# A change to a kernel

A Trainium2 kernel in raw Bass. Each change is traced through the code before it is run; then its result is given, and at the end why.

## The inputs

From the reference program:

~~~python
kernel_name = 'mk_gnn_preln_d4_gnn_r16_dd09b7'
~~~

The reference program's inputs, by name, type and shape:

~~~text
x: float32 [6250, 128]
src: int32 [106250]
dst: int32 [106250]
edge_type_500: int32 [106250]
L0_gnn_rel_emb: float32 [500, 128]
L0_gnn_W_neighbor: float32 [128, 128]
L0_gnn_loop_weight: float32 [128, 128]
L1_gnn_W_in: float32 [128, 256]
L1_gnn_b_in: float32 [256]
L1_gnn_router_W: float32 [3, 512, 8]
L1_gnn_router_b: float32 [3, 8]
L1_gnn_weak_W: float32 [3, 4, 256, 256]
L1_gnn_weak_b: float32 [3, 4, 256]
L1_gnn_strong_W1: float32 [3, 4, 256, 512]
L1_gnn_strong_b1: float32 [3, 4, 512]
L1_gnn_strong_W2: float32 [3, 4, 512, 256]
L1_gnn_strong_b2: float32 [3, 4, 256]
L1_gnn_conf_W: float32 [3, 256, 1]
L1_gnn_conf_b: float32 [3, 1]
L1_gnn_W_out: float32 [256, 128]
L1_gnn_b_out: float32 [128]
L2_gnn_W1: float32 [128, 128]
L2_gnn_b1: float32 [128]
L2_gnn_W2: float32 [128, 1]
L2_gnn_b2: float32 [1]
L2_gnn_W4: float32 [128, 128]
L2_gnn_b4: float32 [128]
L3_gnn_Wl: float32 [3, 128, 128]
L3_gnn_bl: float32 [3, 128]
L3_gnn_Wr: float32 [3, 128, 128]
~~~

## The kernel

This version passes the check below. Parts that the changes do not touch are left out, as marked.

~~~python
import concourse.bass as bass
from concourse import mybir
from contextlib import ExitStack, contextmanager
N = 6250
E = 106250
D = 128
H = 256
RELS = 500
NE = 8
NW = 4
P = 128
GROUP = 4
WIN = 64
RING = 16
HALF = RING // 2
GROUPS = RING // GROUP
TILES = -(-E // P)
STEPS = -(-TILES // RING)
ROW = GROUP * P
SETS = -(-E // (ROW * P))
TCOLS = SETS * P * GROUP
GCOLS = SETS * P
NB = -(-N // P) + 1
SPARE_BLOCK = NB - 1
NPAD = NB * P
SPARE = SPARE_BLOCK * P
# ... lines 27 to 33 left out
LANES = 3
# ... lines 35 to 41 left out
TYPE_COLS = 4 * TINY
# ... lines 43 to 47 left out
L2_EPS = 1e-12
LEAST = 1e-35
FP = mybir.dt.float32
# ... lines 51 to 56 stand in the diff
U32 = mybir.dt.uint32
ALU = mybir.AluOpType
ACT = mybir.ActivationFunctionType
# ... lines 60 to 70 left out
def turns(eng, first, end):
    yield from range(first, end)
class Chain:
    def __init__(self, eng, sem):
        self.eng, self.sem, self.n = eng, sem, 0
# ... lines 76 to 81 left out
        self.sem, self.names = sem, names.split()
# ... lines 83 to 89 left out
        self.eng, self.mine, self.i, self.next = eng, mine, i, 0
    def done(self, name, ins, wait=False):
# ... lines 92 to 101 left out
        self.eng.nop(nofuse=True)
def gnn_kernel(nc, t, out):
    ctx = ExitStack()
    with ctx:
        def sb(name, shape, dt=FP):
            return ctx.enter_context(nc.sbuf_tensor(name, shape, dt))
        def dram(name, shape, dt=FP):
            return nc.dram_tensor(name, shape, dt, kind="Internal").ap()
        bank = [ctx.enter_context(nc.semaphore(f"signal{k}")) for k in range(32)]
        gathered = [ctx.enter_context(nc.semaphore(f"gathered{k}")) for k in range(RING)]
# ... lines 112 to 114 left out
        def sbuf(name, shape, dt=FP):
            uses[0] += 1
            return nc.sbuf_tensor(f"{name}_{uses[0]}", shape, dt)
        def psum(name, shape):
            uses[0] += 1
            return nc.psum_tensor(f"{name}_{uses[0]}", shape, FP)
# ... lines 121 to 124 left out
        rows_yh = dram("rows_yh", [NPAD, YH])
# ... lines 126 to 135 left out
        acc = sb("acc", [P, 2, NPAD])
# ... lines 137 to 141 left out
        win = sb("win", [1, GCOLS], I32)
        more = sb("more", [1, 1], I32)
        step_block = sb("step_block", [1, STEPS], I32)
        tail_start = sb("tail_start", [1, 1], I32)
        iota_row0 = sb("iota_row0", [P, P])
        iota_row = sb("iota_row", [P, WIN])
        iota_col0 = sb("iota_col0", [P, 1])
        iota_col = sb("iota_col", [P, 1])
        ident = sb("ident", [P, P])
        ones = sb("ones", [P, P])
# ... lines 152 to 162 left out
        def setup():
            with ExitStack() as tmp:
                ip = tmp.enter_context(psum("setup_ps", [P, 8, 512]))
                stage = acc[:, :, :].rearrange("p a n -> p (a n)")
# ... lines 167 to 177 left out
                minr = part(STEPS, 1)
                endr = part(NB, 1)
                stepr = part(STEPS, 1)
# ... lines 181 to 190 left out
                with phase(nc, bank, "zeroed", "loaded", "filled", "pool_own", "consts", "own_s", "masked",
# ... lines 192 to 224 left out
                    def _(pool):
                        nc.gpsimd.memset(irow[0][:, cols:TCOLS], 0)
                        nc.gpsimd.memset(irow[2][:, cols:TCOLS], 0).then_inc(zeroed, 1)
                        nc.gpsimd.memset(ident[:, :], 0.0).then_inc(pool_own, 1)
# ... lines 229 to 252 left out
                    def _(dve):
# ... lines 254 to 279 left out
                        own(nc.vector.tensor_reduce(minr, basef[:, 0:STEPS * GROUPS].rearrange("o (s g) -> o s g", g=GROUPS),
                                                    AX.X, ALU.min))
                        own(nc.vector.tensor_tensor(touch, minr.unsqueeze(1).to_broadcast([1, NB, STEPS]),
                                                    endr.unsqueeze(2).to_broadcast([1, NB, STEPS]), ALU.is_le))
                        own(nc.vector.tensor_tensor(touch, touch, stepr.unsqueeze(1).to_broadcast([1, NB, STEPS]), ALU.mult))
# ... lines 285 to 288 left out
                        own(nc.vector.tensor_scalar(mayber, mayber, float(2 * STEPS), 1.0, ALU.mult, ALU.add))
                        own(nc.vector.tensor_scalar(timer, timer, mayber, None, ALU.add))
                        own(nc.vector.tensor_tensor(hit, timer.unsqueeze(1).to_broadcast([1, STEPS, NB]),
                                                    stepr.unsqueeze(2).to_broadcast([1, STEPS, NB]), ALU.is_equal))
# ... lines 293 to 295 left out
                        own(nc.vector.tensor_tensor(hit, hit, br.unsqueeze(1).to_broadcast([1, STEPS, NB]), ALU.mult))
# ... lines 297 to 299 left out
                    def _(pe):
# ... lines 301 to 303 left out
                        for k in range(3):
                            for a in range(SETS):
                                for q in range(GROUP):
                                    c = a * ROW + q * P
                                    nc.tensor.transpose(ip[:, SETS * k + a, q * P:(q + 1) * P], frow[k][:, c:c + P],
                                                        ident[:, :])
                        nc.tensor.transpose(ip[0:SETS, 6, 0:P], least, ident[:, :])
                        nc.tensor.transpose(ip[0:1, 7, 0:P], span, ident[:, :]).then_inc(transposed, 1)
        def first_norm():
            with ExitStack() as tmp:
                st = tmp.enter_context(sbuf("st", [P, NB, 6]))
                mean, var, rstd, shift = (tmp.enter_context(sbuf(f"c{k}", [P, NB]))[:, :] for k in range(4))
                acc_all = acc[:, :, :].rearrange("p a n -> p (a n)")
# ... lines 317 to 321 left out
                with phase(nc, bank, "own_s", "var_s", "root", "scaled", "h_done", "first", "second", "left", "third",
# ... lines 323 to 325 left out
                    def _(dve):
                        own = Chain(dve, own_s)
                        with dve.Fori(0, NB) as b:
                            nc.vector.bn_stats(st[:, bass.ds(b, 1), :], x_nodes[:, bass.ds(b, 1), :]).then_inc(own_s, 1)
                        dve.wait_ge(own_s, NB)
                        own.n = NB
                        m0, v0, m1, v1 = st[:, :, 1], st[:, :, 2], st[:, :, 4], st[:, :, 5]
# ... lines 333 to 352 left out
                    def _(act):
# ... lines 354 to 356 left out
                        for q in range(parts):
                            with act.Fori(q * per, (q + 1) * per) as b:
                                one = bass.ds(b, 1)
# ... lines 360 to 364 left out
                            nc.scalar.copy(cut[:, some, 0, :], h_nodes[:, some, :]).then_inc(first, 1)
                            act.wait_ge(left, q + 1)
                            nc.scalar.copy(cut[:, some, 1, :], r_nodes[:, some, :]).then_inc(second, 1)
# ... lines 368 to 379 left out
        def start_sums():
            with phase(nc, bank, "none") as (block, _sems):
                @block.vector
                def _(dve):
                    nc.vector.memset(acc[:, 0, :], 0.0)
                @block.gpsimd
                def _(pool):
                    nc.gpsimd.memset(acc[:, 1, :], 0.0)
        def first_round():
            with phase(nc, bank, "none") as (block, _sems):
                @block.vector
                def _(dve):
                    nc.vector.tensor_copy(win[0:1, :], win_base[0:1, :])
                    nc.vector.tensor_copy(iota_row[:, :], iota_row0[:, 0:WIN])
                    nc.vector.tensor_copy(iota_col[:, :], iota_col0[:, :])
        def next_round():
            with phase(nc, bank, "none") as (block, _sems):
                @block.vector
                def _(dve):
                    nc.vector.tensor_scalar(iota_row[:, :], iota_row[:, :], float(WIN), None, ALU.add)
                    nc.vector.tensor_scalar(iota_col[:, :], iota_col[:, :], float(WIN), None, ALU.add)
                    nc.vector.tensor_scalar(win[0:1, :], win[0:1, :], WIN, SPARE, ALU.add, ALU.min)
        def edge_pass(table, width, work, edge_net=None, prologue=None):
            first_round()
# ... lines 404 to 414 stand in the diff
                         "small_loaded", "large_loaded", "down_loaded"]
                if edge_net:
                    (w2, b2) = edge_net
                    onehot_t = tmp.enter_context(sbuf("onehot_t", [WIN, 2, HALF * P], B16))
                    relb = tmp.enter_context(sbuf("relb", [WIN, 2, HALF * P]))
                    ywin = tmp.enter_context(sbuf("ywin", [WIN, GROUPS, PARTS * D], B16))
                    hidden = tmp.enter_context(sbuf("hidden", [P, GROUP, D]))
                    dot = tmp.enter_context(sbuf("dot", [P, 2, GROUP]))
# ... lines 423 to 436 stand in the diff
                                per_tile(i, k)
                                for one in due:
                                    while one[1] <= k:
                                        one[1] = next(one[0], RING)
                            for w, _ in due:
                                assert next(w, None) is None, "all of a block's work has its place in the step"
                        def when_due(load):
                            return load if work.LATE and eng is not nc.sync else load()
                        def block_at(i):
                            return eng.value_load(step_block[0:1, bass.ds(i, 1)], min_val=0, max_val=SPARE_BLOCK)
                        if loop == "edges":
                            work.credits(eng)
                            step(0, [])
                            if work.LATE:
                                step(1, [work.part(eng, 0, when_due(lambda: block_at(1)), GROUPS + BANKS_FREE)])
                                for i in turns(eng, 2, STEPS):
                                    works = [work.late_part(eng, i - 2, block_at(i - 1) if eng is nc.sync else None, routed=True),
                                             work.part(eng, i - 1, when_due(lambda: block_at(i)), i * GROUPS + BANKS_FREE)]
                                    step(i, works[::-1] if eng is nc.sync else works)
                                for _ in work.late_part(eng, STEPS - 2, block_at(STEPS - 1) if eng is nc.sync else None):
                                    pass
                            else:
                                def full_step(i, per_tile):
                                    b = None if eng is nc.tensor else when_due(lambda: block_at(i))
                                    step(i, [work.part(eng, i - 1, b, i * GROUPS + BANKS_FREE)], per_tile)
                                for i in turns(eng, 1, STEPS - (1 if per_tile_last else 0)):
# ... lines 463 to 468 stand in the diff
                            work.credits(eng)
                            with eng.Fori(0, LAST + 1 - start) as i:
                                b = nc.s_assert_within(start + i, 0, LAST, skip_runtime_bounds_check_because="i ends at LAST")
                                for _ in work.part(eng, i, when_due(lambda: b), None):
                                    pass
                                if work.LATE:
                                    for _ in work.late_part(eng, i, b):
                                        pass
                    BANKS_FREE = 2
                    @block.gpsimd
                    def _(pool):
                        if loop != "edges":
                            return
                        for i in turns(pool, 0, STEPS):
                            for k in range(RING):
                                h, c = divmod(k, HALF)
                                if c == 0:
                                    pool.wait_ge(idx_ready, i * 2 + (h + 1))
# ... lines 487 to 493 stand in the diff
                    def _(act):
                        def load_rel(i, h):
                            act.wait_ge(onehot_ready, (i - 1) * 2 + (h + 1))
                            load_targets(i, h)
                        def load_targets(i, h):
                            act.dma_start(relb[:, h, :].rearrange("p (g j) -> p g j", j=ROW),
                                          rel_rows[bass.ds(i * GROUPS + h * 2, 2), :].unsqueeze(0).to_broadcast((WIN, 2, ROW))
                                          ).then_inc(sem[f"rel_loaded{h}"], 16)
                        def load_window(i, g):
# ... lines 503 to 508 stand in the diff
                        def tile(i, k):
                            g, q = divmod(k, GROUP)
                            if k % HALF == stage_at:
                                for j in range(k // HALF * HALF, (k // HALF + 1) * HALF):
                                    act.wait_ge(gathered[j], i * 16 + 16)
                                act.nop(nofuse=True)
                                stage(i, k // HALF, (i + 1) * RING + k // HALF * HALF)
                            if edge_net and q == 0:
                                if g % 2 == 0:
                                    load_rel(i + 1, g // 2)
                                load_window(i + (g + 2) // GROUPS, (g + 2) % GROUPS)
# ... lines 520 to 525 stand in the diff
                            if edge_net:
# ... lines 527 to 533 stand in the diff
                                act.wait_ge(sem[f"ywin_loaded{k}"], STEPS * 16 + 16)
                    @block.sync
                    def _(sp):
                        if prologue and loop == "edges":
                            prologue(sp, sem["small_loaded"], sem["large_loaded"], sem["down_loaded"])
                        over(sp, lambda i, k: None)
                    @block.vector
                    def _(dve):
                        def one_hots(i, h):
                            dve.wait_ge(tiles_done, i * RING + HALF * (h + 1))
                            cols = rel[:, bass.ds(i * RING + h * HALF, HALF)].unsqueeze(2).to_broadcast([P, HALF, WIN])
                            places = iota_row[:, :].unsqueeze(1).to_broadcast([P, HALF, WIN])
                            if edge_net:
                                dve.wait_ge(sem[f"rel_loaded{h}"], i * 16 + 16)
                                nc.vector.tensor_scalar(onehot_t[:, h, :], relb[:, h, :], iota_col[0:WIN, 0:1], None,
                                                        ALU.is_equal)
                            nc.vector.tensor_tensor(onehot[:, h, :, :], places, cols, ALU.is_equal).then_inc(onehot_ready, 1)
                        def dots(i, g):
                            n = i * (2 * GROUPS) + 2 * g
                            k = g * GROUP
                            dve.wait_ge(sem["z_done"], i * GROUPS + (g + 1))
                            nc.vector.tensor_tensor(hidden[:, :, :], zt[:, g % 2, :, :], ring[:, k:k + GROUP, 0:D],
# ... lines 556 to 564 left out
                        def tile(i, k, ahead=True):
                            g, q = divmod(k, GROUP)
                            if edge_net and q == 0:
                                dve.wait_ge(sem["weight_done"], i * GROUPS + (g + 1))
                                dve.wait_ge(tiles_done, i * RING + GROUP * (g + 3))
                                j = g * GROUP % HALF
                                nc.vector.tensor_tensor(onehot_w[:, g % 2, :, :], onehot[:, g // 2, j:j + GROUP, :],
                                                        weight[:, g % 2, :].unsqueeze(2).to_broadcast([P, GROUP, WIN]),
                                                        ALU.mult).then_inc(sem["weighted"], 1)
                            if q == 0 and g % 2 == 0:
                                one_hots(i + g // 2, 1 - g // 2)
                            if q < GROUP - 1:
# ... lines 577 to 600 stand in the diff
                    def _(pe):
                        def tile_sum(ap, lhs, rhs, first, last=False):
                            return nc.tensor.matmul(ap, lhs, rhs, start=first, stop=last, skip_group_check=True)
                        def hidden_net(i, k):
# ... lines 605 to 608 left out
                            if q == 0:
                                pe.wait_ge(sem[f"ywin_loaded{g}"], i * 16 + 16)
                            for c in range(PARTS):
                                last = nc.tensor.matmul(zt[:, g % 2, q, :], onehot_t[:, g // 2, (k % HALF) * P:(k % HALF + 1) * P],
# ... lines 613 to 632 stand in the diff
                            if k % HALF == 0:
                                pe.wait_ge(onehot_ready, i * 2 + (k // HALF + 1))
                            if q == 0:
                                pe.wait_ge(added, i * GROUPS + (g + 1))
                            burst = width == H
                            if burst and q < GROUP - 1:
                                return
                            for j in range(k - q if burst else k, k + 1):
                                pe.wait_ge(gathered[j], i * 16 + 16)
                                hot = onehot[:, g // 2, j % HALF, :]
                                for a in range(width // D):
                                    for c in range(PARTS):
                                        lo = c * width + a * D
                                        last = tile_sum(sums[:, g % 2, a * WIN:(a + 1) * WIN], ring[:, j, lo:lo + D],
                                                        hot, j % GROUP == 0 and a == 0 and c == 0, j % GROUP == GROUP - 1)
                            if q == GROUP - 1:
                                last.then_inc(tiles_done, GROUP)
                        if loop == "edges":
                            pe.sem_inc(tiles_done, RING)
                            if edge_net:
# ... lines 653 to 659 stand in the diff
                    with phase(nc, bank, *names, pool_dmas=gathered) as (block, sems):
                        programs(block, sems, "edges")
                    next_round()
                with phase(nc, bank, *names) as (block, sems):
# ... lines 664 to 669 stand in the diff
                self.act = Results(sem["act_result"], self.ACT)
                self.dve = Results(sem["dve_result"], self.DVE)
                self.pe2 = self.act2 = self.dve2 = None
# ... lines 673 to 687 left out
                    eng.sem_inc(self.sem["finished"], 1)
                    eng.sem_inc(self.sem["block_out"], 16)
            def part(self, eng, i, b, added):
# ... lines 691 to 696 stand in the diff
                for e, f in ((nc.tensor, self.late_pe), (nc.scalar, self.late_act), (nc.vector, self.late_dve),
                             (nc.sync, self.late_sp)):
                    if e is eng:
                        yield from (f(eng, Maker(eng, self.results(eng)[1], i), i, b, routed) if e is nc.tensor
# ... lines 701 to 709 left out
            def sums_ready(self, m, added):
                if added is not None:
                    m.eng.wait_ge(self.sem["added"], added)
# ... lines 713 to 729 left out
            def norm_dve(self, m, x, s, at):
                m.done("stats", nc.vector.bn_stats(s[:, 0:6], x), wait=True)
                m.eng.nop(nofuse=True)
                m.done("meanvar", nc.vector.bn_aggr(s[:, 6:8], s[:, 0:6]), wait=True)
                m.done("var_eps", nc.vector.tensor_scalar(s[:, 8:9], s[:, 7:8], LN_EPS, None, ALU.add))
                yield at
                m.need(self.act, "norm_root")
                m.done("rstd", nc.vector.reciprocal(s[:, 10:11], s[:, 9:10]), wait=True)
                m.done("shift", nc.vector.scalar_tensor_tensor(out=s[:, 11:12], in0=s[:, 6:7], scalar=-1.0,
                                                               in1=s[:, 10:11], op0=ALU.mult, op1=ALU.mult))
            def norm_act(self, m, x, s, h, at):
                m.need(self.dve, "var_eps")
                m.done("norm_root", nc.scalar.activation(s[:, 9:10], s[:, 8:9], ACT.Sqrt))
                yield at
                m.need(self.dve, "shift")
                m.done("h_row", nc.scalar.activation(h, x, ACT.Relu, bias=s[:, 11:12], scale=s[:, 10:11]))
        def rows_of(table, b, lo=0, hi=None):
            return table[bass.ds(b * P, P), lo:(hi or table.shape[1])]
        class Layer0(Work):
# ... lines 749 to 754 left out
            def buffers(self, tmp):
                s = {n: tmp.enter_context(sbuf(n, [P, w])) for n, w in
                     (("h", D), ("x", D), ("agg", P), ("deg", P), ("ht", P), ("rdeg", P), ("u", D), ("col", 4),
                      ("st", 12), ("h2", D), ("h2t", P), ("row", H), ("left", H))}
                s["cut"] = tmp.enter_context(sbuf("cut", [P, PARTS, H], B16))
                p = {n: tmp.enter_context(psum(n, [P, 512])) for n in ("pa", "pb", "pc")}
                return s, p
            def on_sp(self, sp, m, i, b, added):
# ... lines 763 to 765 left out
                self.stored(m, [(rdeg_dram[:, bass.ds(b * P, P)], s["rdeg"][:, :])])
# ... lines 767 to 773 left out
                yield RING
            def on_act(self, act, m, i, b, added):
                s, p = self.b
                blk = bass.ds(b * P, P)
                self.sums_ready(m, added)
                nc.scalar.copy(s["agg"][:, :], acc[:, 0, blk])
                m.done("sums_in", nc.scalar.copy(s["deg"][:, :], acc[:, 1, blk]), wait=True)
                m.apart()
                nc.scalar.copy(acc[:, 0, blk], zeros[:, :])
                m.done("cleared", nc.scalar.copy(acc[:, 1, blk], zeros[:, :]))
# ... lines 784 to 787 left out
                yield from self.norm_act(m, s["x"][:, :], s["st"], s["h2"][:, :], 8)
                yield 9
                m.need(self.pe, "h2_t")
                m.done("h2_t_sb", nc.scalar.copy(s["h2t"][:, :], p["pa"][:, 0:P]))
            def on_dve(self, dve, m, i, b, added):
# ... lines 793 to 796 left out
                m.done("deg_sb", nc.vector.tensor_copy(node_deg[:, bass.ds(b, 1)], p["pb"][:, P:P + 1]))
                m.done("deg1", nc.vector.tensor_scalar(col[:, 1:2], p["pb"][:, P:P + 1], 1.0, None, ALU.max), wait=True)
                m.done("rdeg", nc.vector.reciprocal(node_rdeg[:, bass.ds(b, 1)], col[:, 1:2]))
# ... lines 800 to 815 left out
                yield from self.norm_dve(m, s["x"][:, :], s["st"], 8)
# ... lines 817 to 839 left out
        class Layer1(Work):
# ... lines 841 to 1042 left out
            def late_pe(self, pe, m, i, b, routed):
# ... lines 1044 to 1057 left out
                for a in range(2):
                    ins = nc.tensor.transpose(p["misc"][:, a * P:(a + 1) * P], s["row"][:, a * P:(a + 1) * P], ident[:, :])
# ... lines 1060 to 1068 left out
                m.done("h2_t", nc.tensor.transpose(p["misc"][:, 0:P], s["hn"][:, :], ident[:, :]))
# ... lines 1070 to 1072 left out
            def late_sp(self, sp, m, i, b):
# ... lines 1074 to 1091 left out
                yield RING
# ... lines 1093 to 1096 left out
            def late_act(self, act, m, i, b):
# ... lines 1098 to 1102 left out
                m.done("row_t_sb", nc.scalar.copy(s["ht2"][:, :, :], p["misc"][:, 0:H].rearrange("p (a j) -> p a j", j=P)))
                yield 7
                m.need(self.dve2, "var_eps")
                m.done("norm_root", nc.scalar.activation(s["st"][:, 9:10], s["st"][:, 8:9], ACT.Sqrt))
                yield 9
                m.need(self.dve2, "shift")
                m.done("h_row", nc.scalar.activation(s["hn"][:, :], s["x"][:, :], ACT.Relu, bias=s["st"][:, 11:12],
                                                     scale=s["st"][:, 10:11]))
                yield 10
                m.need(self.pe2, "h2_t")
                m.done("h2_t_sb", nc.scalar.copy(s["hnt"][:, :], p["misc"][:, 0:P]))
            def late_dve(self, dve, m, i, b):
# ... lines 1115 to 1130 left out
                x, st = s["x"][:, :], s["st"]
                m.done("stats", nc.vector.bn_stats(st[:, 0:6], x), wait=True)
                dve.nop(nofuse=True)
                m.done("meanvar", nc.vector.bn_aggr(st[:, 6:8], st[:, 0:6]), wait=True)
                m.done("var_eps", nc.vector.tensor_scalar(st[:, 8:9], st[:, 7:8], LN_EPS, None, ALU.add))
                yield 8
                m.need(self.act2, "norm_root")
                m.done("rstd", nc.vector.reciprocal(st[:, 10:11], st[:, 9:10]), wait=True)
                m.done("shift", nc.vector.scalar_tensor_tensor(out=st[:, 11:12], in0=st[:, 6:7], scalar=-1.0,
                                                               in1=st[:, 10:11], op0=ALU.mult, op1=ALU.mult))
                yield 12
                m.need(self.pe2, "h2_w")
                dve.wait_ge(self.sem["block_out"], i * 48 + 16)
                m.done("next_y", nc.vector.tensor_copy(s["yh"][:, 0:D], p["misc"][:, 0:D]))
                m.done("y_b1", nc.vector.tensor_tensor(s["u"][:, :], p["misc"][:, 0:D], self.last["b1"], ALU.add), wait=True)
# ... lines 1146 to 1151 stand in the diff
            def __init__(self, w4, b4):
                self.w4, self.b4 = w4, b4
            def buffers(self, tmp):
                s = {n: tmp.enter_context(sbuf(n, [P, w])) for n, w in
                     (("h", D), ("x", D), ("agg", P), ("wsum", P), ("ht", P), ("u", D), ("v", D), ("col", 1),
                      ("st", 12), ("h2", D), ("left", D))}
                s["cut"] = tmp.enter_context(sbuf("cut", [P, PARTS, D], B16))
                p = {n: tmp.enter_context(psum(n, [P, 512])) for n in ("pa", "pb", "pc")}
                return s, p
            def on_sp(self, sp, m, i, b, added):
                s, _ = self.b
                self.loads(m, [(s["h"][:, :], rows_of(rows_yh, b, D, YH)), (s["x"][:, :], rows_of(x_rows, b))])
# ... lines 1164 to 1166 left out
                self.stored(m, [(rows_of(rows128[0], b), s["h2"][:, :])])
# ... lines 1168 to 1170 left out
                yield RING
            def on_act(self, act, m, i, b, added):
                s, _ = self.b
                blk = bass.ds(b * P, P)
                self.sums_ready(m, added)
                nc.scalar.copy(s["agg"][:, :], acc[:, 0, blk])
                m.done("sums_in", nc.scalar.copy(s["wsum"][0:1, :], acc[0:1, 1, blk]), wait=True)
# ... lines 1178 to 1218 stand in the diff
            stage = acc[:, :, :].rearrange("p a n -> p (a n)")
            src_i, dst_i, type_i = (stage[:, k * TCOLS:(k + 1) * TCOLS].bitcast(I32) for k in range(3))
            fine = TCOLS // FINE
            with ExitStack() as tmp:
                def part(name, shape, dt=FP):
# ... lines 1224 to 1234 left out
                ps = tmp.enter_context(psum("begin_ps", [P, 512]))
# ... lines 1236 to 1314 left out
        def first_layer(block_base, column_of, places, begin, embp, wn, wl, w_in, b_in):
# ... lines 1316 to 1319 left out
            sheets = [flat[:, 0:words].bitcast(F16).rearrange("p (s n) -> p s n", n=HALF_COLS),
                      acc[:, :, :].rearrange("p a n -> p (a n)")[:, 0:words].bitcast(F16).rearrange("p (s n) -> p s n", n=HALF_COLS)]
# ... lines 1322 to 1324 left out
            with ExitStack() as tmp:
                def part(name, shape, dt=FP):
                    return tmp.enter_context(sbuf(name, shape, dt))
                held = part("held", [P, HELD, BATCH, LANES, FIELDS])
                hot = part("hot", [P, 2, LANES, 5, TYPE_COLS], B16)
# ... lines 1330 to 1338 left out
                h2, h2t = h_in, ht
                spare = acc[:, :, :].rearrange("p a n -> p (a n)")[:, words:]
# ... lines 1341 to 1345 left out
                st, mv = part("st", [P, 4, 6]), part("mv", [P, 4, 2])
# ... lines 1347 to 1352 left out
                with phase(nc, bank, *names) as (block, sems):
# ... lines 1354 to 1371 left out
                    def _(sp):
                        def load_edges(b):
                            if b >= HELD:
                                sp.wait_ge(hot_done, BATCH * (b - HELD + 1))
                            for n in range(BATCH):
                                at = sp.value_load(begin[0:1, b * BATCH + n:b * BATCH + n + 1], min_val=0,
                                                   max_val=TCOLS * P - LANES * P)
# ... lines 1379 to 1534 left out
                    def _(pe):
# ... lines 1536 to 1630 left out
                        nc.tensor.matmul(deg_ps[:, 0:1], ones[:, :], total[:, :], start=True, stop=True).then_inc(sem["totalled"], 1)
# ... lines 1632 to 1700 left out
        def far_sums(table, tmp, relations=None):
            ring = tmp.enter_context(sbuf("far_ring", [P, GROUP, PARTS * D], B16))
            hot = tmp.enter_context(sbuf("far_hot", [P, GROUP, WIN], B16))
# ... lines 1704 to 1708 left out
            with ExitStack() as own:
                sums = own.enter_context(psum("far_ps", [P, 512]))
# ... lines 1711 to 1723 left out
                with nc.Fori(0, rounds):
                    with phase(nc, bank, "idx_ready", "hot_ready", "summed", "added", pool_dmas=gathered) as (block, sems):
                        idx_ready, hot_ready, summed, added = sems
# ... lines 1727 to 1729 left out
                        def _(act):
                            act.sem_inc(added, 1)
                            with act.Fori(0, steps(act)) as i:
                                act.wait_ge(added, i + 1)
# ... lines 1734 to 1736 left out
                                nc.scalar.copy(idx[:, 0, :], src_idx[:, bass.ds(i * GROUP, GROUP)]).then_inc(idx_ready, 1)
# ... lines 1738 to 1754 left out
                        def _(dve):
                            with dve.Fori(0, steps(dve)) as i:
                                dve.wait_ge(added, i + 1)
                                cols = rel[:, bass.ds(i * GROUP, GROUP)].unsqueeze(2).to_broadcast([P, GROUP, WIN])
                                places = iota_row[:, :].unsqueeze(1).to_broadcast([P, GROUP, WIN])
                                nc.vector.tensor_tensor(hot[:, :, :], places, cols, ALU.is_equal).then_inc(hot_ready, 1)
                                w = dve.value_load(win[0:1, bass.ds(i, 1)], min_val=0, max_val=SPARE)
                                dve.wait_ge(summed, i + 1)
                                nc.vector.tensor_tensor(acc[:, 0:two, bass.ds(w, WIN)], acc[:, 0:two, bass.ds(w, WIN)],
                                                        sums[:, 0:two * WIN].rearrange("p (a j) -> p a j", j=WIN),
                                                        ALU.add).then_inc(added, 1)
# ... lines 1766 to 1784 left out
        def blocks_again(work):
            with ExitStack() as tmp:
                bufs = work.buffers(tmp)
                names = ["added", "finished", "block_in", "block_out", "pe_result", "act_result", "dve_result"]
                with phase(nc, bank, *names) as (block, sems):
                    work.bind(dict(zip(names, sems)), bufs, False)
                    def over(eng):
                        start = eng.value_load(far[0:1, 2:3], min_val=0, max_val=SPARE_BLOCK)
                        work.credits(eng)
                        with eng.Fori(0, SPARE_BLOCK + 1 - start) as i:
                            b = nc.s_assert_within(start + i, 0, SPARE_BLOCK,
                                                   skip_runtime_bounds_check_because="i ends at SPARE_BLOCK")
                            for _ in work.part(eng, i, b, None):
                                pass
# ... lines 1799 to 1810 left out
        def dense_pass(l, w3, bufs):
# ... lines 1812 to 1822 left out
            with ExitStack() as tmp:
                ps = tmp.enter_context(psum("agg_ps", [P, 2, 512]))
                xt_ps, xw_ps, aw_ps, sq_ps = (tmp.enter_context(psum(n, [P, 512])) for n in ("xt_ps", "xw_ps", "aw_ps", "sq_ps"))
                with phase(nc, bank, *names) as (block, sems):
# ... lines 1827 to 1898 left out
                    def _(act):
                        for g in range(halves + 1):
# ... lines 1901 to 1908 left out
                            if g < halves:
                                act.wait_ge(sem["xt_done"], g + 1)
                                nb = len(blocks_of(g))
                                nc.scalar.copy(xt[:, 0:nb * P], xt_ps[:, 0:nb * P]).then_inc(sem["xt_in"], 1)
# ... lines 1913 to 1988 left out
        def dense_layers(lay, w3):
# ... lines 1990 to 2008 left out
            with phase(nc, bank, "stored") as (block, (stored,)):
# ... lines 2010 to 2013 left out
                def _(sp):
                    sp.dma_start(parts128[1][SPARE:NPAD, :], parts128[0][SPARE:NPAD, :]).then_inc(stored, 16)
# ... lines 2016 to 2210 left out
~~~

## The check

Each version is built for the chip and then run in the instruction-level simulator with its race detector on. The run must end, and the outputs must be finite and agree with the reference within bounds. A version can fail by a data race, a semaphore race, a deadlock, NaN or inf, wrong values, a read of memory that it has not written, or a refusal by the build. The simulator fills memory that was never written with NaN and refuses most reads of bytes that still belong to an earlier tile.

## Change 1, to the kernel above

~~~diff
--- before.py
+++ after.py
@@ -51,6 +51,7 @@
 F16 = mybir.dt.float16
 B16 = mybir.dt.bfloat16
 PARTS = 3
+LAST_GROUP = STEPS * GROUPS - 1
 YH = 2 * D
 FR = mybir.dt.float32r
 I32 = mybir.dt.int32
@@ -404,11 +405,11 @@
             n_sums = 2
             rounds = nc.values_load(more[0:1, 0:1], min_val=0, max_val=NPAD // WIN) + 1
             with ExitStack() as tmp:
-                ring = tmp.enter_context(sbuf("ring", [P, RING, YH], FP) if edge_net
+                ring = tmp.enter_context(sbuf("ring", [P, RING, YH + 1], FP) if edge_net
                                          else sbuf("ring", [P, RING, PARTS * width], B16))
                 onehot = tmp.enter_context(sbuf("onehot", [P, 2, HALF, WIN], FP if edge_net else B16))
                 idx = tmp.enter_context(sbuf("idx", [P, 2, HALF], I32))
-                sums = tmp.enter_context(psum("sums", [P, 2, 512]))
+                sums = tmp.enter_context(psum("sums", [P, 2, 256 if edge_net else 512]))
                 bufs = work.buffers(tmp)
                 names = ["idx_ready", "onehot_ready", "tiles_done", "added", "finished", "block_in", "late_in", "block_out",
                          "pe_result", "act_result", "dve_result", "pe_late", "act_late", "dve_late",
@@ -423,14 +424,16 @@
                     weight = tmp.enter_context(sbuf("weight", [P, 2, GROUP]))
                     onehot_w = tmp.enter_context(sbuf("onehot_w", [P, 2, GROUP, WIN]))
                     zt = tmp.enter_context(psum("zt", [P, 2, GROUP, P]))
+                    by_target = tmp.enter_context(psum("by_target", [WIN, 2, 512]))
+                    held_sums = tmp.enter_context(sbuf("held_sums", [WIN, 2, D + 1]))
                     names += ["rel_loaded0", "rel_loaded1", "z_done", "net_own", "dot_done", "weight_done",
-                              "weighted"] + [f"ywin_loaded{g}" for g in range(GROUPS)]
+                              "weighted", "copied", "turned"] + [f"ywin_loaded{g}" for g in range(GROUPS)]
                 def programs(block, sems, loop):
                     sem = dict(zip(names, sems))
                     tiles_done, added, finished = sem["tiles_done"], sem["added"], sem["finished"]
                     idx_ready, onehot_ready = sem["idx_ready"], sem["onehot_ready"]
                     work.bind(sem, bufs, loop == "edges")
-                    def over(eng, per_tile, per_tile_last=None):
+                    def over(eng, per_tile, per_tile_last=None, flush=None):
                         def step(i, works, per_tile=per_tile):
                             due = [[w, 0] for w in works]
                             for k in range(RING):
@@ -463,6 +466,8 @@
                                     full_step(i, per_tile)
                                 if per_tile_last:
                                     full_step(STEPS - 1, per_tile_last)
+                            if flush:
+                                flush()
                             work.leave(eng, STEPS - 1)
                         else:
                             start = eng.value_load(tail_start[0:1, 0:1], min_val=0, max_val=LAST)
@@ -487,7 +492,7 @@
                                 pool.wait_ge(tiles_done, i * RING + (k + 1))
                                 pool.nop(nofuse=True)
                                 nc.gpsimd.indirect_dma_start(
-                                    ring[:, k, :], None, table,
+                                    ring[:, k, 0:YH] if edge_net else ring[:, k, :], None, table,
                                     bass.IndirectOffsetOnAxis(ap=idx[:, h, c:c + 1].bitcast(U32), axis=0),
                                 ).then_inc(gathered[k], 16)
                     @block.scalar
@@ -503,6 +508,11 @@
                             w = act.value_load(win[0:1, bass.ds(i * GROUPS + g, 1)], min_val=0, max_val=SPARE)
                             act.wait_ge(tiles_done, i * RING + GROUP * (g + 1))
                             act.dma_start(ywin[:, g, :], parts_yb[bass.ds(w, WIN), :]).then_inc(sem[f"ywin_loaded{g}"], 16)
+                        def copy_sums(n):
+                            act.wait_ge(tiles_done, RING + GROUP * (n + 1))
+                            if n >= 2:
+                                act.wait_ge(sem["turned"], n - 1)
+                            nc.scalar.copy(held_sums[:, n % 2, :], by_target[:, n % 2, 0:D + 1]).then_inc(sem["copied"], 1)
                         def stage(i, h, col):
                             nc.scalar.copy(idx[:, h, :], src_idx[:, bass.ds(col, HALF)]).then_inc(idx_ready, 1)
                         stage_at = GROUP
@@ -520,6 +530,8 @@
                                 act.wait_ge(sem["dot_done"], i * GROUPS + (g + 1))
                                 nc.scalar.activation(weight[:, g % 2, :], dot[:, g % 2, :], ACT.Sigmoid,
                                                      bias=b2).then_inc(sem["weight_done"], 1)
+                            if edge_net and q == 1 and i * GROUPS + g >= 1:
+                                copy_sums(i * GROUPS + g - 1)
                         if loop == "edges":
                             for h in range(2):
                                 stage(0, h, h * HALF)
@@ -527,7 +539,7 @@
                                 for k in range(2):
                                     load_targets(0, k)
                                     load_window(0, k)
-                        over(act, tile)
+                        over(act, tile, flush=(lambda: copy_sums(LAST_GROUP)) if edge_net else None)
                         if edge_net and loop == "edges":
                             for k in range(2):
                                 act.wait_ge(sem[f"rel_loaded{k}"], STEPS * 16 + 16)
@@ -577,24 +589,33 @@
                                 return
                             if edge_net and (ahead or g < GROUPS - 1):
                                 dots(i + (g + 1) // GROUPS, (g + 1) % GROUPS)
+                            if edge_net:
+                                if i * GROUPS + g >= 1:
+                                    add_sums(i * GROUPS + g - 1)
+                                return
                             w = dve.value_load(win[0:1, bass.ds(i * GROUPS + g, 1)], min_val=0, max_val=SPARE)
                             dve.wait_ge(tiles_done, i * RING + (GROUP * (g + 1) + RING))
                             dve.wait_ge(added, i * GROUPS + (g + 2))
-                            if edge_net:
-                                nc.vector.tensor_tensor(acc[0:1, 1, bass.ds(w, WIN)], acc[0:1, 1, bass.ds(w, WIN)],
-                                                        sums[0:1, g % 2, WIN:2 * WIN], ALU.add)
-                            n = 1 if edge_net else n_sums
                             nc.vector.tensor_tensor(
-                                acc[:, 0:n, bass.ds(w, WIN)], acc[:, 0:n, bass.ds(w, WIN)],
-                                sums[:, g % 2, 0:n * WIN].rearrange("p (a j) -> p a j", j=WIN),
+                                acc[:, 0:n_sums, bass.ds(w, WIN)], acc[:, 0:n_sums, bass.ds(w, WIN)],
+                                sums[:, g % 2, 0:n_sums * WIN].rearrange("p (a j) -> p a j", j=WIN),
                                 ALU.add).then_inc(added, 1)
+                        def add_sums(n):
+                            w = dve.value_load(win[0:1, bass.ds(n, 1)], min_val=0, max_val=SPARE)
+                            dve.wait_ge(sem["turned"], n + 1)
+                            dve.wait_ge(added, n + 2)
+                            nc.vector.tensor_tensor(acc[0:1, 1, bass.ds(w, WIN)], acc[0:1, 1, bass.ds(w, WIN)],
+                                                    sums[0:1, n % 2, WIN:2 * WIN], ALU.add)
+                            nc.vector.tensor_tensor(acc[:, 0, bass.ds(w, WIN)], acc[:, 0, bass.ds(w, WIN)],
+                                                    sums[:, n % 2, 0:WIN], ALU.add).then_inc(added, 1)
                         if loop == "edges":
                             dve.sem_inc(added, 2)
                             one_hots(0, 0)
                         if edge_net:
                             if loop == "edges":
+                                nc.vector.memset(ring[:, :, YH:YH + 1], 1.0)
                                 dots(0, 0)
-                            over(dve, tile, lambda i, k: tile(i, k, ahead=False))
+                            over(dve, tile, lambda i, k: tile(i, k, ahead=False), lambda: add_sums(LAST_GROUP))
                         else:
                             over(dve, tile)
                     @block.tensor
@@ -613,20 +634,29 @@
                                                         ywin[:, g, c * D:(c + 1) * D], start=(c == 0), stop=(c == PARTS - 1))
                             if q == GROUP - 1:
                                 last.then_inc(sem["z_done"], 1)
+                        def turn_sums(n):
+                            pe.wait_ge(sem["copied"], n + 1)
+                            pe.wait_ge(added, n + 2)
+                            nc.tensor.transpose(sums[:, n % 2, 0:WIN], held_sums[:, n % 2, 0:D], ident[0:WIN, 0:WIN])
+                            nc.tensor.matmul(sums[0:1, n % 2, WIN:2 * WIN], held_sums[:, n % 2, D:D + 1], ident[0:WIN, 0:WIN],
+                                             start=True, stop=True).then_inc(sem["turned"], 1)
                         def net_tile(i, k, ahead=True):
                             g, q = divmod(k, GROUP)
                             if k + GROUP < RING:
                                 hidden_net(i, k + GROUP)
                             elif ahead:
                                 hidden_net(i + 1, k + GROUP - RING)
+                            n = i * GROUPS + g
+                            if q == 2 and n >= 1:
+                                turn_sums(n - 1)
                             if q < GROUP - 1:
                                 return
-                            pe.wait_ge(added, i * GROUPS + (g + 1))
-                            pe.wait_ge(sem["weighted"], i * GROUPS + (g + 1))
+                            if n >= 2:
+                                pe.wait_ge(sem["copied"], n - 1)
+                            pe.wait_ge(sem["weighted"], n + 1)
                             for j in range(GROUP):
-                                hot = onehot_w[:, g % 2, j, :]
-                                tile_sum(sums[:, g % 2, 0:WIN], ring[:, g * GROUP + j, D:YH], hot, j == 0)
-                                last = tile_sum(sums[0:1, g % 2, WIN:2 * WIN], ones[:, 0:1], hot, False, j == GROUP - 1)
+                                last = nc.tensor.matmul(by_target[:, g % 2, 0:D + 1], onehot_w[:, g % 2, j, :],
+                                                        ring[:, g * GROUP + j, D:YH + 1], start=(j == 0), stop=(j == GROUP - 1))
                             last.then_inc(tiles_done, GROUP)
                         def tile(i, k):
                             g, q = divmod(k, GROUP)
@@ -653,7 +683,7 @@
                                 for k in range(GROUP):
                                     hidden_net(0, k)
                         if edge_net:
-                            over(pe, net_tile, lambda i, k: net_tile(i, k, ahead=False))
+                            over(pe, net_tile, lambda i, k: net_tile(i, k, ahead=False), lambda: turn_sums(LAST_GROUP))
                         else:
                             over(pe, tile)
                 with nc.Fori(0, rounds):
@@ -664,6 +694,7 @@
                     programs(block, sems, "blocks")
         class Work:
             LATE = False
+            BEGIN = 0
             def bind(self, sem, bufs, in_pass):
                 self.sem, self.b, self.in_pass = sem, bufs, in_pass
                 self.pe = Results(sem["pe_result"], self.PE)
@@ -691,6 +722,7 @@
                 for e, f in ((nc.tensor, self.on_pe), (nc.scalar, self.on_act), (nc.vector, self.on_dve), (nc.sync, self.on_sp)):
                     if e is eng:
                         if not self.LATE:
+                            yield self.BEGIN
                             eng.wait_ge(self.sem["finished"], i + 1)
                         yield from f(eng, Maker(eng, self.results(eng)[0], i), i, b, added)
             def late_part(self, eng, i, b, routed=False):
@@ -1146,6 +1178,7 @@
                 self.cut_dve(m, s["u"][:, :], s["left"][:, 0:D], [s["cut"][:, c * D:(c + 1) * D] for c in range(PARTS)])
                 m.done("next_h", nc.vector.tensor_copy(s["yh"][:, D:H], s["hn"][:, :]))
         class Layer2(Work):
+            BEGIN = 4
             PE = "agg_t w_col h_t h_w4"
             ACT = "sums_in cleared norm_root h_row"
             DVE = "w_sb h_t_sb part0 part1 part2 new_x " + Work.NORM_DVE + Work.CUT
@@ -1178,41 +1211,41 @@
                 m.apart()
                 nc.scalar.copy(acc[:, 0, blk], zeros[:, :])
                 m.done("cleared", nc.scalar.copy(acc[0:1, 1, blk], zeros[0:1, :]))
-                yield 8
-                yield from self.norm_act(m, s["x"][:, :], s["st"], s["h2"][:, :], 10)
+                yield 10
+                yield from self.norm_act(m, s["x"][:, :], s["st"], s["h2"][:, :], 12)
             def on_dve(self, dve, m, i, b, added):
                 s, p = self.b
-                yield 2
+                yield 6
                 m.need(self.pe, "w_col")
                 m.done("w_sb", nc.vector.tensor_copy(s["col"][:, :], p["pb"][:, P:P + 1]))
-                yield 5
+                yield 7
                 m.need(self.pe, "h_t")
                 m.done("h_t_sb", nc.vector.tensor_copy(s["ht"][:, :], p["pa"][:, 0:P]))
                 self.loaded(m, 2)
                 m.need(self.dve, "w_sb")
                 m.done("part0", nc.vector.scalar_tensor_tensor(out=s["u"][:, :], in0=s["h"][:, :], scalar=s["col"][:, :],
                                                                in1=p["pb"][:, 0:P], op0=ALU.mult, op1=ALU.subtract))
-                yield 7
+                yield 9
                 m.need(self.pe, "h_w4")
                 m.done("part1", nc.vector.tensor_tensor(s["v"][:, :], p["pc"][:, 0:D], self.b4, ALU.add), wait=True)
                 m.done("part2", nc.vector.scalar_tensor_tensor(out=s["v"][:, :], in0=s["v"][:, :],
                                                                scalar=node_deg[:, bass.ds(b, 1)], in1=s["u"][:, :],
                                                                op0=ALU.mult, op1=ALU.add), wait=True)
                 m.done("new_x", nc.vector.tensor_tensor(s["x"][:, :], s["x"][:, :], s["v"][:, :], ALU.add), wait=True)
-                yield from self.norm_dve(m, s["x"][:, :], s["st"], 9)
-                yield 10
+                yield from self.norm_dve(m, s["x"][:, :], s["st"], 11)
+                yield 12
                 m.need(self.act, "h_row")
                 self.cut_dve(m, s["h2"][:, :], s["left"][:, :], [s["cut"][:, c, :] for c in range(PARTS)])
             def on_pe(self, pe, m, i, b, added):
                 s, p = self.b
-                yield 1
+                yield 5
                 m.need(self.act, "sums_in")
                 m.done("agg_t", nc.tensor.transpose(p["pb"][:, 0:P], s["agg"][:, :], ident[:, :]))
                 m.done("w_col", nc.tensor.matmul(p["pb"][:, P:P + 1], s["wsum"][0:1, :], ones[0:1, 0:1], start=True, stop=True))
-                yield 4
+                yield 6
                 self.loaded(m, 2)
                 m.done("h_t", nc.tensor.transpose(p["pa"][:, 0:P], s["h"][:, :], ident[:, :]))
-                yield 6
+                yield 8
                 m.need(self.dve, "h_t_sb")
                 m.done("h_w4", nc.tensor.matmul(p["pc"][:, 0:D], s["ht"][:, :], self.w4, start=True, stop=True))
         def edge_codes(block_base, column_of, places, begin):
~~~

### Trace

1. The diff, hunk by hunk.
- `LAST_GROUP = STEPS * GROUPS - 1`: 52 * 4 - 1 = 207.
- With an edge net, `ring` gains a column (YH + 1 = 257) and `sums` becomes `[P, 2, 256]`.
- New PSUM `by_target` `[64, 2, 512]`, new SBUF `held_sums` `[64, 2, 129]`, new semaphores `copied` and `turned`.
- `over` takes a `flush`, run after the last step and before `work.leave`.
- The gather writes `ring[:, k, 0:YH]`.
- ACT: `copy_sums(n-1)` at q == 1 of group n, and a flush.
- DVE: `add_sums(n-1)` at q == 3, a memset of ring column 256, and a flush.
- PE: `turn_sums(n-1)` at q == 2. The tile matmul now writes `by_target` and waits on `copied` instead of `added`.
- `Work.BEGIN` is yielded before the `finished` wait. Layer2 uses 4, with its later yields moved.

2. PSUM total: `sums` is 2*256*4 = 2048 bytes, one bank. `pa`, `pb`, `pc` take three, `zt` (2*4*128*4 = 4096) two, `by_target` two. That is exactly 8. Could another tensor hold a bank across the pass? `setup_ps` is `[P, 8, 512]`, all eight banks, so no long-lived PSUM tensor precedes it, and no printed line of `edge_pass` adds one. It fits. SBUF grows by 64 + 1032 bytes per partition; no total can be formed.

3. Semaphores: the base list has 17 names, the edge net had 7 plus four `ywin_loaded`, and two are added: 30. `bank` holds 32.

4. Shapes. The tile matmul has stationary `onehot_w[:, g % 2, j, :]` [128, 64], moving `ring[:, .., D:YH + 1]` [128, 129] and output [64, 129], within one bank, all fp32. The transpose takes [64, 128] with a 64x64 identity to [128, 64]. The row matmul takes [64, 1] and [64, 64] to [1, 64], giving held[j, D] at column j. With column 256 equal to 1.0, held[:, D] is the sum of weights, which the old `ones[:, 0:1]` matmul gave. Values agree.

5. Is column 256 written before PE reads it? `nc.vector.memset(ring[:, :, YH:YH + 1], 1.0)` precedes every `weighted` increment on DVE, and PE waits `weighted >= n + 1`. The gathers write 0:YH only, so no later DMA touches those bytes and none collides with the memset. Closed by `pe.wait_ge(sem["weighted"], n + 1)`.

6. `sums` now has both halves in one bank. Does PE write half n%2 while DVE reads the other? PE waits `added >= n + 2`. The counter starts at 2 and `add_sums(m)` leaves m + 3, so the wait means `add_sums(n-1)` is complete. DVE waits `turned >= n + 1` before reading, and PE's next write waits for that read. For n = 0, 2 >= 2 passes; for n = 207, 209 is what `add_sums(206)` leaves. The bank is never shared in time.

7. The row matmul's `start=True` clears bits in quadrant 0 of that bank after the transpose wrote there. The Trainium skill's PSUM page says only bits are cleared, not data, and nothing accumulates onto the transpose result. The increment sits on the matmul alone; the TensorE page says matmuls complete in program order, so the transpose has landed too.

8. `by_target`: half n%2 is rewritten after `copied >= n - 1`, meaning copy n-2 is complete. ACT copies after `tiles_done >= 16 + 4(n+1)`, which PE reaches after tile n. The halves are separate banks, so ACT on n-1 and PE on n do not collide. `held_sums`: ACT rewrites for n after `turned >= n - 1`, meaning turn n-2 is complete. All three rings are depth two with exact counts.

9. The removed `added` wait in `net_tile`: did anything else lean on it? `onehot_w` reuse is held by `tiles_done >= i*RING + GROUP*(g+3)`, which is 16 + 4(n-1), tile n-2. `zt` half (n+1)%2 was last read by `dots(n-1)`, on DVE before weighted n-1, and PE waited for that count in tile n-1. Gather reuse follows `tiles_done`, still raised after the last ring read. Nothing is lost.

10. DVE accumulation: windows of successive groups may overlap. `add_sums(n)` waits `added >= n + 2`, so add n-1 has completed; its row add precedes the incrementing add in the strict FIFO. Only one input is in PSUM.

11. Is there a cycle in a middle group n? ACT q=0 needs `dots(n)` (DVE, group n-1 q=3), which needs `z_done` from PE's `hidden_net` at group n-1 q=3, called before that tile's tail waits. ACT q=1 needs tile n-1; PE q=2 needs that copy; DVE q=3 needs that turn and `z_done` of n+1 from PE q=3. PE q=3 needs weighted n from DVE q=0, which needs ACT q=0. Every edge points to an earlier or same position.

12. Layer2's work in step i. ACT waits `added >= 4i + 2`, which `add_sums(4i-1)` gives at DVE k=3; that needs PE k=2 and ACT k=1. With the old start at k=0 ACT would have blocked ahead of its own k=1 copy; `BEGIN = 4` puts the wait after it. Then ACT sums k=4, PE k=5, DVE `w_sb` k=6, PE `h_t` k=6, DVE k=7, PE `h_w4` k=8, DVE k=9 through `var_eps`, ACT root k=10, DVE k=11, ACT `h_row` k=12, DVE cut k=12. Against the tiles: ACT's k=12 tile needs `dots` from DVE k=11, and DVE k=12 needs the weight issued before ACT's k=12 work. All close. Yields stay at or below 12 or are RING, so the assert that work is exhausted holds on the printed generators.

13. Clearing a block against the delayed add: the copy and clear still follow the last add of step i-1, because the count 4i + 2 includes group 4i-1. Only its place moved.

14. The end: groups 0 to 206 are handled inside the loop. The flush runs copy, turn and add for 207 on ACT, PE and DVE, in dependency order, before `leave`. The "blocks" phase takes the other branch and flushes nothing. Loop indices are Python integers through `range`, so `i * GROUPS + g >= 1` is decided at build time. Other works have `BEGIN` 0.

15. Weighing: no fault was found. The riskiest new access is PE writing `sums` in the bank DVE reads; `pe.wait_ge(added, n + 2)` closes it. Remaining risk lies in SBUF space and the omitted lines of `hidden_net` and `on_sp`. The forecast is a pass.

Verdict before the run: it passes the check (chance of passing: 87 in 100).

### Result

The version passed the check. It also gave the right result on a Trainium2 chip.

## Why change 1 passed

A near version failed with a data race:

~~~text
PsumBankConflict: PSUM bank conflict (core 0): PE WRITE(sums_178) and the earlier DVE READ(sums_178) both use PSUM bank 0, partitions 0-31, and nothing orders them: the earlier instruction is DVE instruction #7681 and engine PE is only synchronized with DVE instructions through #7679.
Prior Instruction I-122991 : DVE TensorTensor out=[dt.float32@acc_set:R[DVE_tmp_122994][[12800, 128], [1, 64]]] in=[dt.float32@acc_set:R[DVE_tmp_122994][[12800, 128], [1, 64]], dt.float32@sums_178_set:[[512, 128], [1, 64]]] op=AluOpType.add  update:S[signal3]++1
[cut]
~~~

From that version to this one:

~~~diff
--- before.py
+++ after.py
@@ -637,5 +637,5 @@
                         def turn_sums(n):
                             pe.wait_ge(sem["copied"], n + 1)
-                            pe.wait_ge(added, n + 1)
+                            pe.wait_ge(added, n + 2)
                             nc.tensor.transpose(sums[:, n % 2, 0:WIN], held_sums[:, n % 2, 0:D], ident[0:WIN, 0:WIN])
                             nc.tensor.matmul(sums[0:1, n % 2, WIN:2 * WIN], held_sums[:, n % 2, D:D + 1], ident[0:WIN, 0:WIN],
~~~

The riskiest place is `sums`, which shrinks to `psum("sums", [P, 2, 256 if edge_net else 512])`. Two halves of 256 fp32 make 2 * 256 * 4 = 2048 bytes, so both now lie in one PSUM bank. Alternating `n % 2` therefore no longer keeps PE off the bank that DVE reads.

`add_sums(m)` brings `added` to m + 3, since DVE starts it at 2. In `turn_sums(n)`, the line `pe.wait_ge(added, n + 2)` thus waits for `add_sums(n-1)`, the reader of the other half. `add_sums(n)` waits for `turned` at n + 1, so writer and reader alternate.

The near version waited only for n + 1, which is `add_sums(n-2)`. That protects the same half but leaves the last add free to overlap the next transpose. The message shows this: a PE write and a DVE read of `sums_178`, both in bank 0, partitions 0-31, with PE synchronized only through #7679 and not #7681. The DVE operand, 128 partitions by 64 columns, fits the second add of `add_sums`; which PE instruction and which half is not printed, so the transpose after the weak wait is likely.

The rule is in the message and in the Trainium skill's PSUM page: order accesses by bank and quadrant, not by address. This version also gave the right result on a chip; the near version there: not run.

The trace in hindsight. The forecast was right. Step 6 decided it: it saw both halves in one bank and recounted the wait. For n = 0 it is 2 >= 2, and for n = 207 the 209 is what `add_sums(206)` leaves, 206 + 3. The near version shows that this risk was real. The result settles the SBUF total that step 2 could not form, and the doubts over left-out lines of `hidden_net` and `on_sp` that step 15 kept open, as far as these runs reach. Step 9 rested partly on `hidden_net` lines that are left out.

To carry over. When a double-buffered PSUM tensor is shrunk so that both halves fall in one bank, recount each writer's wait: it must cover the reader of the other half too, one count later than the wait that protects the same half.
